# Selective-scan readout: skip term and Y evacuation moved between engines

A Trainium2 kernel in raw Bass, reviewed for correctness before it was run.

## The reference

~~~python
import numpy as np
import jax
import jax.numpy as jnp
def _softmax(x, axis=-1):
    return jax.nn.softmax(x, axis=axis)
def _gelu(x):
    return jax.nn.gelu(x, approximate=True)
def _silu(x):
    return jax.nn.silu(x)
def _sigmoid(x):
    return jax.nn.sigmoid(x)
def _layernorm(x, axis=-1, eps=1e-05):
    m = jnp.mean(x, axis=axis, keepdims=True)
    v = jnp.var(x, axis=axis, keepdims=True)
    return (x - m) / jnp.sqrt(v + eps)
def _scatter_add(tgt, idx, src, axis=0):
    return tgt.at[idx].add(src)
def _segment_sum(src, seg, n):
    return jax.ops.segment_sum(src, seg, n)
kernel_name = 'mk_conv_attn_hybrid_d2_conv_nhwc768_r2_c5be90'
def setup_inputs(seed: int=0):
    np.random.seed(seed)
    _w = jnp.asarray
    def _rec_inputs():
        import jax
        import jax.numpy as jnp
        _gk = jax.random.key(seed)
        x = -0.0004039 + 1 * jax.random.normal(jax.random.fold_in(_gk, 1), (4, 32, 32, 384), jnp.float32)
        return x
    x = _rec_inputs()
    def _L0_conv_setup():
        import jax, jax.numpy as jnp
        import numpy as np
        B_, H_, W_, DM = (4, 32, 32, 384)
        DI = int(0.5 * DM)
        N = 16
        R = -(-DM // 16)
        K = 4
        def selective_scan(xs, dts, As, Bs, Cs, Dsk):
            u = jnp.moveaxis(xs, -1, 0)
            d = jnp.moveaxis(dts, -1, 0)
            Bt = jnp.moveaxis(Bs, -1, 0)
            Ct = jnp.moveaxis(Cs, -1, 0)
            def step(h, inp):
                u_t, d_t, B_t, C_t = inp
                dA = jnp.exp(d_t[..., None] * As)
                h = h * dA + (d_t * u_t)[..., None] * B_t[:, :, None, :]
                y = jnp.einsum('bkcn,bkn->bkc', h, C_t)
                return (h, y)
            h0 = jnp.zeros(u.shape[1:] + (As.shape[-1],), u.dtype)
            _, ys = jax.lax.scan(step, h0, (u, d, Bt, Ct))
            ys = jnp.moveaxis(ys, 0, -1)
            return ys + Dsk[None, :, :, None] * xs
        key = jax.random.key(seed)
        ks = jax.random.split(key, 8)
        s = lambda i, shape, sc=0.02: jax.random.normal(ks[i], shape, jnp.float32) * sc
        return dict(x=jax.random.normal(ks[0], (B_, H_, W_, DM), jnp.float32), in_proj_w=s(1, (2 * DI, DM)), conv_w=s(2, (DI, 1, 3, 3)), conv_b=jnp.zeros((DI,), jnp.float32), x_proj_w=s(3, (K, R + 2 * N, DI)), dt_projs_w=s(4, (K, DI, R)), dt_projs_b=s(5, (K, DI)), A_logs=jnp.log(jnp.tile(jnp.arange(1, N + 1, dtype=jnp.float32)[None, :], (K * DI, 1))), Ds=jnp.ones((K * DI,), jnp.float32), out_norm_g=jnp.ones((DI,), jnp.float32), out_norm_b=jnp.zeros((DI,), jnp.float32), out_proj_w=s(6, (DM, DI)))
    _L0_conv_all = _L0_conv_setup()
    _L0_conv_in = {k: v for k, v in _L0_conv_all.items() if k in ('in_proj_w', 'conv_w', 'conv_b', 'x_proj_w', 'dt_projs_w', 'dt_projs_b', 'A_logs', 'Ds', 'out_norm_g', 'out_norm_b', 'out_proj_w')}
    del _L0_conv_all
    def _L1_attn_setup():
        import jax, jax.numpy as jnp
        import numpy as np
        NUM_HEADS = 12
        key = jax.random.key(seed)
        k1, k2, k3 = jax.random.split(key, 3)
        B, N, C = (2, 2048, 384)
        x = jax.random.normal(k1, (B, N, C), dtype=jnp.float32)
        w_qkv = jax.random.normal(k2, (C, 3 * C), dtype=jnp.float32) * 0.02
        b_qkv = jnp.zeros((3 * C,), dtype=jnp.float32)
        w_proj = jax.random.normal(k3, (C, C), dtype=jnp.float32) * 0.02
        b_proj = jnp.zeros((C,), dtype=jnp.float32)
        return {'x': x, 'w_qkv': w_qkv, 'b_qkv': b_qkv, 'w_proj': w_proj, 'b_proj': b_proj}
    _L1_attn_all = _L1_attn_setup()
    _L1_attn_in = {k: v for k, v in _L1_attn_all.items() if k in ('w_qkv', 'b_qkv', 'w_proj', 'b_proj')}
    del _L1_attn_all
    def _L1_ffn_setup():
        import jax, jax.numpy as jnp
        import numpy as np
        import math
        SQRT_2_OVER_PI = math.sqrt(2.0 / math.pi)
        def gelu(x):
            return x * 0.5 * (1.0 + jnp.tanh(SQRT_2_OVER_PI * (x + 0.044715 * x * x * x)))
        key = jax.random.key(seed)
        ks = jax.random.split(key, 6)
        B, S, D, M, E = (8, 256, 384, 1536, 8)
        return {'x': jax.random.normal(ks[0], (B, S, D), dtype=jnp.float32), 'router_w': jax.random.normal(ks[1], (D, E), dtype=jnp.float32) * (1.0 / np.sqrt(D)), 'w1': jax.random.normal(ks[2], (E, D, M), dtype=jnp.float32) * (1.0 / np.sqrt(D)), 'b1': jax.random.normal(ks[3], (E, M), dtype=jnp.float32) * 1e-06, 'w2': jax.random.normal(ks[4], (E, M, D), dtype=jnp.float32) * (1.0 / np.sqrt(M)), 'b2': jax.random.normal(ks[5], (E, D), dtype=jnp.float32) * 1e-06}
    _L1_ffn_all = _L1_ffn_setup()
    _L1_ffn_in = {k: v for k, v in _L1_ffn_all.items() if k in ('router_w', 'w1', 'b1', 'w2', 'b2')}
    del _L1_ffn_all
    return {'x': x, 'L0_conv_in_proj_w': _L0_conv_in['in_proj_w'], 'L0_conv_conv_w': _L0_conv_in['conv_w'], 'L0_conv_conv_b': _L0_conv_in['conv_b'], 'L0_conv_x_proj_w': _L0_conv_in['x_proj_w'], 'L0_conv_dt_projs_w': _L0_conv_in['dt_projs_w'], 'L0_conv_dt_projs_b': _L0_conv_in['dt_projs_b'], 'L0_conv_A_logs': _L0_conv_in['A_logs'], 'L0_conv_Ds': _L0_conv_in['Ds'], 'L0_conv_out_norm_g': _L0_conv_in['out_norm_g'], 'L0_conv_out_norm_b': _L0_conv_in['out_norm_b'], 'L0_conv_out_proj_w': _L0_conv_in['out_proj_w'], 'L1_attn_w_qkv': _L1_attn_in['w_qkv'], 'L1_attn_b_qkv': _L1_attn_in['b_qkv'], 'L1_attn_w_proj': _L1_attn_in['w_proj'], 'L1_attn_b_proj': _L1_attn_in['b_proj'], 'L1_ffn_router_w': _L1_ffn_in['router_w'], 'L1_ffn_w1': _L1_ffn_in['w1'], 'L1_ffn_b1': _L1_ffn_in['b1'], 'L1_ffn_w2': _L1_ffn_in['w2'], 'L1_ffn_b2': _L1_ffn_in['b2']}
def reference(x, L0_conv_in_proj_w, L0_conv_conv_w, L0_conv_conv_b, L0_conv_x_proj_w, L0_conv_dt_projs_w, L0_conv_dt_projs_b, L0_conv_A_logs, L0_conv_Ds, L0_conv_out_norm_g, L0_conv_out_norm_b, L0_conv_out_proj_w, L1_attn_w_qkv, L1_attn_b_qkv, L1_attn_w_proj, L1_attn_b_proj, L1_ffn_router_w, L1_ffn_w1, L1_ffn_b1, L1_ffn_w2, L1_ffn_b2):
    import jax
    import jax.numpy as jnp
    def _L0_conv_ref(x, in_proj_w, conv_w, conv_b, x_proj_w, dt_projs_w, dt_projs_b, A_logs, Ds, out_norm_g, out_norm_b, out_proj_w):
        import jax, jax.numpy as jnp
        import numpy as np
        B_, H_, W_, DM = (4, 32, 32, 384)
        DI = int(0.5 * DM)
        N = 16
        R = -(-DM // 16)
        K = 4
        def selective_scan(xs, dts, As, Bs, Cs, Dsk):
            u = jnp.moveaxis(xs, -1, 0)
            d = jnp.moveaxis(dts, -1, 0)
            Bt = jnp.moveaxis(Bs, -1, 0)
            Ct = jnp.moveaxis(Cs, -1, 0)
            def step(h, inp):
                u_t, d_t, B_t, C_t = inp
                dA = jnp.exp(d_t[..., None] * As)
                h = h * dA + (d_t * u_t)[..., None] * B_t[:, :, None, :]
                y = jnp.einsum('bkcn,bkn->bkc', h, C_t)
                return (h, y)
            h0 = jnp.zeros(u.shape[1:] + (As.shape[-1],), u.dtype)
            _, ys = jax.lax.scan(step, h0, (u, d, Bt, Ct))
            ys = jnp.moveaxis(ys, 0, -1)
            return ys + Dsk[None, :, :, None] * xs
        B, H, W, _ = x.shape
        L = H * W
        xz = x @ in_proj_w.T
        xh, z = jnp.split(xz, 2, axis=-1)
        xc = jnp.transpose(xh, (0, 3, 1, 2))
        xc = jax.lax.conv_general_dilated(xc, conv_w, (1, 1), 'SAME', feature_group_count=DI)
        xc = jax.nn.silu(xc + conv_b[None, :, None, None])
        x_flat = xc.reshape(B, DI, L)
        x_t = jnp.transpose(xc, (0, 1, 3, 2)).reshape(B, DI, L)
        x_hwwh = jnp.stack([x_flat, x_t], 1)
        xs = jnp.concatenate([x_hwwh, jnp.flip(x_hwwh, -1)], 1)
        x_dbl = jnp.einsum('bkdl,kcd->bkcl', xs, x_proj_w)
        dts, Bs, Cs = jnp.split(x_dbl, [R, R + N], axis=2)
        dts = jnp.einsum('bkrl,kdr->bkdl', dts, dt_projs_w)
        dts = jax.nn.softplus(dts + dt_projs_b[None, :, :, None])
        As = -jnp.exp(A_logs).reshape(K, DI, N)
        out_y = selective_scan(xs, dts, As, Bs, Cs, Ds.reshape(K, DI))
        inv_y = jnp.flip(out_y[:, 2:4], -1)
        wh_y = jnp.transpose(out_y[:, 1].reshape(B, DI, W, H), (0, 1, 3, 2)).reshape(B, DI, L)
        invwh_y = jnp.transpose(inv_y[:, 1].reshape(B, DI, W, H), (0, 1, 3, 2)).reshape(B, DI, L)
        y = out_y[:, 0] + inv_y[:, 0] + wh_y + invwh_y
        y = jnp.transpose(y, (0, 2, 1)).reshape(B, H, W, DI)
        mu = y.mean(-1, keepdims=True)
        var = y.var(-1, keepdims=True)
        y = (y - mu) / jnp.sqrt(var + 1e-05) * out_norm_g + out_norm_b
        y = y * jax.nn.silu(z)
        return y @ out_proj_w.T
    def _L1_attn_ref(x, w_qkv, b_qkv, w_proj, b_proj):
        import jax, jax.numpy as jnp
        import numpy as np
        NUM_HEADS = 12
        B, N, C = x.shape
        H = NUM_HEADS
        D = C // H
        qkv = (x @ w_qkv + b_qkv).reshape(B, N, 3, H, D).transpose(2, 0, 3, 1, 4)
        q, k, v = (qkv[0], qkv[1], qkv[2])
        attn = jnp.einsum('bhnd,bhmd->bhnm', q, k) / jnp.sqrt(jnp.float32(D))
        out = jnp.einsum('bhnm,bhmd->bhnd', attn, v)
        out = out.transpose(0, 2, 1, 3).reshape(B, N, C)
        return out @ w_proj + b_proj
    def _L1_ffn_ref(x, router_w, w1, b1, w2, b2):
        import jax, jax.numpy as jnp
        import numpy as np
        import math
        SQRT_2_OVER_PI = math.sqrt(2.0 / math.pi)
        def gelu(x):
            return x * 0.5 * (1.0 + jnp.tanh(SQRT_2_OVER_PI * (x + 0.044715 * x * x * x)))
        B, S, D = x.shape
        E = router_w.shape[1]
        T = B * S
        C = T // E
        xf = x.reshape(T, D)
        router_logits = xf @ router_w
        router_probs = jax.nn.softmax(router_logits, axis=-1)
        expert_gate = jnp.max(router_probs, axis=-1)
        expert_index = jnp.argmax(router_probs, axis=-1)
        expert_mask = jax.nn.one_hot(expert_index, E, dtype=xf.dtype)
        position_in_expert = (jnp.cumsum(expert_mask, axis=0) * expert_mask).astype(jnp.int32)
        expert_mask = expert_mask * (position_in_expert < C).astype(xf.dtype)
        expert_mask_flat = jnp.sum(expert_mask, axis=-1)
        expert_gate = expert_gate * expert_mask_flat
        combine = (expert_gate * expert_mask_flat)[:, None, None] * jax.nn.one_hot(expert_index, E, dtype=xf.dtype)[:, :, None] * jax.nn.one_hot(position_in_expert, C, dtype=xf.dtype)
        dispatch = (combine != 0).astype(xf.dtype)
        expert_inputs = jnp.einsum('td,tec->ecd', xf, dispatch)
        h = gelu(jnp.einsum('ecd,edm->ecm', expert_inputs, w1) + b1[:, None, :])
        expert_outputs = gelu(jnp.einsum('ecm,emd->ecd', h, w2) + b2[:, None, :])
        out = jnp.einsum('ecd,tec->td', expert_outputs, combine)
        return out.reshape(B, S, D)
    def _gn(v, G=32, eps=1e-05):
        B_, H_, W_, C_ = v.shape
        g = v.reshape(B_, H_, W_, G, C_ // G)
        m = jnp.mean(g, axis=(1, 2, 4), keepdims=True)
        s = jnp.var(g, axis=(1, 2, 4), keepdims=True)
        return ((g - m) / jnp.sqrt(s + eps)).reshape(v.shape)
    def _ln_c(v, eps=1e-06):
        m = jnp.mean(v, axis=-1, keepdims=True)
        s = jnp.var(v, axis=-1, keepdims=True)
        return (v - m) / jnp.sqrt(s + eps)
    def _ln_t(v, eps=1e-05):
        m = jnp.mean(v, axis=-1, keepdims=True)
        s = jnp.var(v, axis=-1, keepdims=True)
        return (v - m) / jnp.sqrt(s + eps)
    def _to_tokens(v):
        B_, H_, W_, C_ = v.shape
        return v.reshape(B_, H_ * W_, C_)
    def _from_tokens(t, like):
        return t.reshape(like.shape)
    x = x + _L0_conv_ref(_gn(x), L0_conv_in_proj_w, L0_conv_conv_w, L0_conv_conv_b, L0_conv_x_proj_w, L0_conv_dt_projs_w, L0_conv_dt_projs_b, L0_conv_A_logs, L0_conv_Ds, L0_conv_out_norm_g, L0_conv_out_norm_b, L0_conv_out_proj_w)
    t = _to_tokens(x)
    t = t + _L1_attn_ref(_ln_t(t), L1_attn_w_qkv, L1_attn_b_qkv, L1_attn_w_proj, L1_attn_b_proj)
    t = t + _L1_ffn_ref(_ln_t(t), L1_ffn_router_w, L1_ffn_w1, L1_ffn_b1, L1_ffn_w2, L1_ffn_b2)
    x = _from_tokens(t, x)
    return x
_drawn_inputs = setup_inputs
def setup_inputs(seed=0):
    import zlib
    import numpy as np
    out = dict(_drawn_inputs(seed))
    spreads = {'L0_conv_conv_b': (0.0, 0.1),
     'L0_conv_Ds': (1.0, 0.6),
     'L0_conv_out_norm_g': (1.0, 0.6),
     'L0_conv_out_norm_b': (0.0, 0.724),
     'L1_attn_b_qkv': (0.0, 0.1),
     'L1_attn_b_proj': (0.0, 0.1)}
    factors = {'L0_conv_conv_w': 3.257,
     'L0_conv_x_proj_w': 64.0,
     'L0_conv_dt_projs_w': 64.0,
     'L0_conv_dt_projs_b': 195.129,
     'L0_conv_A_logs': 64.0,
     'L1_ffn_b1': 200.0,
     'L1_ffn_b2': 200.0}
    for name, (base, spread) in spreads.items():
        noise = np.random.default_rng([zlib.crc32(name.encode()), seed]).standard_normal(out[name].shape)
        drawn = base * np.exp(spread * noise) if base else spread * noise
        out[name] = jnp.asarray(drawn.astype(out[name].dtype))
    for name, factor in factors.items():
        out[name] = (out[name] * factor).astype(out[name].dtype)
    return out
~~~

## The kernel before

This version passed the check below.

Parts that the change does not touch are left out, as marked.

~~~python
from contextlib import ExitStack
import concourse.bass as bass
from concourse import mybir
ALU = mybir.AluOpType
ACT = mybir.ActivationFunctionType
AX = mybir.AxisListType
F32 = mybir.dt.float32
BF16 = mybir.dt.bfloat16
U32 = mybir.dt.uint32
B, HW, C, DI, N, R, K = 4, 32, 384, 192, 16, 24, 4
S = HW * HW
T = B * S
P = 128
CT = C // P
H2 = P // 2
J = DI // H2
NP = B // 2
NQ = NP * 2 * J
OJ = 2 * J
PART = 3
DR = 2 * R
SR = 2 * N
BR = PART * SR
UN = 2 * N
HALF = S // 2
HALVES = 2 * OJ
FETCH_AT = 5
RING = 8
DRING = 2
HRING = 8
LAG = 5
ON_POOL = (1, 4, 7, 10, 13)
LEAD = 4
XRING = 5
PADW = HW + 2
TAPS, PE_TAPS = 9, 4
FILLS = 3 * J
IN_P = 2 * J
MADE = 4
NT = T // P
TB = S // P
NH = 12
HD = C // NH
E, M = 8, 1536
MT = M // P
CAP = T // E
CPT = CAP // P
GRP = 32
A_LOG_MAX = 84.0
DROPPED = 100000.0
CW = C + 2
TURN_AT = 1
# ... lines 53 to 69 left out
POOL_UNITS = [u for u in range(UN) if u % N in ON_POOL]
VEC_UNITS = UN - len(POOL_UNITS)
assert VEC_UNITS % DRING == 0
FILL_ORDER = [("in", im, j) for im in range(2) for j in range(J)] + [("conv", 0, j) for j in range(J)]
# ... lines 74 to 88 left out
class Region:
    def __init__(self, arena, start, end):
        self.arena, self.at, self.end = arena, start, end
    def take(self, *dims, dtype=F32, rows=P):
# ... lines 93 to 105 left out
def hybrid_block_kernel(nc, a, out):
    with ExitStack() as ctx:
        def sem(name):
            return ctx.enter_context(nc.semaphore(name))
        bc_dram = nc.dram_tensor("bc_parts", (2 * NP, BR, 2, 2, S), BF16, kind="Internal").ap()
        dl_dram = nc.dram_tensor("delta", (2 * NQ, P, S), F32, kind="Internal").ap()
        du_dram = nc.dram_tensor("delta_x", (2 * NQ, P, S), F32, kind="Internal").ap()
        b_dram = nc.dram_tensor("b_rows", (2 * NP, 2, SR, S), F32, kind="Internal").ap()
        z_dram = nc.dram_tensor("z_scratch", (NP, P, J, S), F32, kind="Internal").ap()
        slot_in = nc.dram_tensor("slot_in", (E * CAP, CW), F32, kind="Internal").ap()
        tok_dram = nc.dram_tensor("tokens", (T, C), F32, kind="Internal").ap()
        COLS = 53200
        arena = ctx.enter_context(nc.sbuf_tensor("arena", [P, COLS], F32))
        ALWAYS = 3700
        XY = ALWAYS + NQ * S
        BCD = XY + 8 * S
        PRO = XY + 12 * S
# ... lines 123 to 136 left out
        dlt, dux = rb.take(2, S), rb.take(2, S)
        ra = Region(arena, XY, PRO)
        xt = ra.take(2, CT, S)
        w_in, conv_w = ra.take(CT, 2, J, P), ra.take(J, TAPS)
        gn_sel, gn_back = ra.take(CT, GRP), ra.take(CT, P)
        bst, mv, chan = ra.take(B, CT, 2, 6), ra.take(B, CT, 2), ra.take(B, CT, 2)
        gst, gaff, caff = ra.take(B, 4), ra.take(B, 2), ra.take(B, CT, 2)
        xproj_w = ra.take(K, J, P)
        rest = ra.take(S)
        rw = Region(arena, PRO, COLS)
        z_sb, xpad, conv_diag = rw.take(J, S), rw.take(J, PADW, PADW), rw.take(J, PE_TAPS, P)
        tap_sum = rw.take(2, S)
        parts = rw.take(2, PART, S, dtype=BF16)
        rows = rw.take(2, S)
        MAKE = rw.at
        d_mk, u_mk = rw.take(MADE, S), rw.take(MADE, S)
        xt_far = Region(arena, MAKE, MAKE + 2 * CT * S).take(2, CT, S)
        blank = Region(arena, MAKE + 2 * CT * S, MAKE + 2 * MADE * S).take(CPT, CW)
        BLANK_FROM = 2 * CT - MADE
        w_mk = [xy[:, NQ - 2:NQ], tap_sum]
        rs = Region(arena, BCD, COLS)
        xin, decay = rs.take(XRING, S), rs.take(DRING, S)
        c_sb, hst = rs.take(RING, S), rs.take(HRING, S)
        tok = Region(arena, XY, XY + NT * C).take(NT, C)
        R4 = XY + NT * C
        r4 = Region(arena, R4, COLS)
        w_out, mean_w = r4.take(J, C), r4.take(P)
        z4, yt, ysq, yg, rst4 = r4.take(J, HALF), r4.take(J, HALF), r4.take(J, HALF), r4.take(J, HALF), r4.take(HALF)
        x2 = Region(arena, XY - NT * CW, XY).take(NT, CW)
        r5 = Region(arena, R4 + CT * M, COLS)
        xn5, xnT = r5.take(2, C + 1), r5.take(CT, S)
        w_kv, w_qT, w_p = r5.take(CT, 2 * C), r5.take(CT, C), r5.take(CT, C)
        bkv, head_mask, rt_w = r5.take(2, C), r5.take(C), r5.take(CT, E)
        x2T = r5.take(2, CT, P)
        gram, w_row = r5.take(CT, C + 1), r5.take(C)
        x2_cur = r5.take(TB, C)
        bd, w_eff = r5.take(CT, P), r5.take(CT, C)
        m_sb, xk = gram[:, :, 0:C], w_eff
        brow, bproj = r5.take(C), r5.take(C)
        bst5, mv5, rstd5 = r5.take(TB, 6), r5.take(TB, 2), r5.take(TB, 1)
        logit, hot, cpos, tot, run, rank8 = (r5.take(NT, E) for _ in range(6))
        tri = r5.take(P)
# ... lines 179 to 195 left out
        ps = ctx.enter_context(nc.psum_tensor("ps", [P, 8, 512], F32))
        def pair_of_banks(b):
            return ps[:, b:b + 2, :].rearrange("p b c -> p (b c)")
        FILL_PS = [pair_of_banks(0), pair_of_banks(2)]
        DT_PS = [pair_of_banks(4), pair_of_banks(6)]
        def fill_slot(what, a, j):
            return FILL_PS[FILL_ORDER.index((what, a, j)) % 2]
        B_PS = [pair_of_banks(0), pair_of_banks(2)]
        C_PS, Y_PS = pair_of_banks(4), pair_of_banks(6)
        OP_PAIR, OP_BACK, OP_SEEN = (2, 4, 6, 4), (8, 4, 8, 4), 8
# ... lines 206 to 210 left out
        zs_ok, z_st = sem("z_gated"), sem("z_stored")
        token_ok = sem("token_numbers")
        pool_set, dve_c = sem("pool_set"), sem("dve_chain")
        a_cut, a_exp, setup = sem("a_clamped"), sem("a_exp"), sem("dve_setup")
        chan_ok, grp_ok, gaff_ok, caff_ok, xn_ok = (sem(n) for n in ("channel_stats", "group_sums", "group_affine", "channel_affine", "xn_ready"))
        ip_ok, ev_free, xh_ok, xT_ok = sem("slot_filled"), sem("slot_free"), sem("xh_padded"), sem("x_by_columns")
        xp_ok, hi_ok, mid_ok, split_ok = (sem(n) for n in ("xproj_filled", "split_hi", "split_mid", "split_steps"))
        conv_ok = sem("taps_added")
        bc_st, bc_ld = [sem("bc_stored0"), sem("bc_stored1")], sem("bc_loaded")
        ab_ok, dm_st = sem("abs_ready"), [sem(f"delta_stored{i}") for i in range(MADE)]
        dl_ld, du_ld = [sem("delta_in0"), sem("delta_in1")], [sem("delta_x_in0"), sem("delta_x_in1")]
        rows_ok, rows_st, in_ok = sem("rows_copied"), [sem("rows_stored0"), sem("rows_stored1")], sem("input_on_pool")
        b_ld = [sem(f"b_row{i}") for i in range(XRING)]
        dt_ok, dtev_ok, lost_ok, ln_ok = (sem(n) for n in ("dt_filled", "dt_evacuated", "lost_part", "ln_ready"))
        d_ok, du_ok, pd_ok = sem("delta_ready"), sem("delta_x_ready"), sem("delta_uncorrected")
        u_ok, w_ok = sem("u_ready"), sem("w_ready")
        b_ok, c_ok, c_free, dec_ok = (sem(n) for n in ("b_spread", "c_spread", "c_copied", "decay_ready"))
        p1_ok, sc_ok, p2_ok, ya_ok, yev_ok = (sem(n) for n in ("input_ready", "scanned", "readout_ready", "y_added", "y_evacuated"))
        ld4, ld_t, ld_z, yt_ok, mean_ok, yc_ok, sq_ok, var_ok, yn_ok, af_ok, yg_ok, op_ok, ta_ok = (sem(n) for n in (
            "ld_w4", "ld_tokens", "ld_z", "yt_ready", "mean_filled", "centred", "squared", "var_filled", "normed",
            "affine_done", "gated", "outproj_filled", "tokens_added"))
        ld5, xn5_ok, tp_ok, tpc_ok, gr_ok, gc_ok, xk_ok, xkc_ok, vk_ok, bd_ok, m_ok, mc_ok, we_ok, wec_ok, bro_ok = (sem(n) for n in (
            "ld_w5", "tokens_normed", "turned", "turned_copied", "gram_added", "gram_copied", "xk_filled", "xk_copied", "vk_added", "vk_masked",
            "m_filled", "m_copied", "weff_filled", "weff_copied", "bias_row"))
        at_ok, ta2_ok, x2_ok, t2_ok, t2c_ok, lg_ok, lgc_ok = (sem(n) for n in (
            "attn_filled", "attn_added", "x2_ready", "x2_turned", "x2_turned_copied", "logits_filled", "logits_copied"))
        x2s_ok = sem("x2_stored")
        passed = sem("passed")
        gvar_ok, gstd_ok, std_ok = sem("group_var"), sem("group_std"), sem("std_ready")
        tvar_ok, tstd_ok = sem("token_var"), sem("token_std")
        shift_ok, rexp_ok, hot_ok, cum_ok, idx_ok = (sem(n) for n in ("logits_shifted", "router_exp", "one_hot", "cumsum_filled", "slots_ready"))
        zero_st, scat, ld_w, ld_xe, ld_b2 = sem("zeros_stored"), sem("scattered"), [sem("ld_set0"), sem("ld_set1")], sem("ld_slots"), sem("ld_b2")
        xt_ok, xtc_ok, h_ok, hg_ok, o_ok, ob_ok, og_ok, yo_st = (sem(n) for n in (
            "slots_turned", "slots_turned_copied", "h_filled", "h_gelu", "o_filled", "o_biased", "o_gelu", "rows_scattered"))
        meta_ok, res_ld, fin_ok = sem("slot_owner"), sem("residuals_in"), sem("final_ready")
        tok_st, out_st = sem("tokens_kept"), sem("tokens_out")
        CONSTS = [
            (ident, "ident"), (ones, "ones"), (a_neg, "a_logs"), (dt_bias, "dt_bias"), (d_two, "ds"),
            (conv_b, "conv_b"), (norm_g, "norm_g"), (norm_b, "norm_b"),
            (b1_col, "b1"), (bq_col, "bq"), (sel_lhs, "sel"), (dt_w[0:DR], "dt_w"),
            (conv_w, "conv_w"), (xproj_w, "xproj_w"),
        ]
        LD_C = 16 * len(CONSTS)
        PLACED = 16 * 2 * PART
# ... lines 255 to 258 left out
        def _(sp):
# ... lines 260 to 317 left out
            def b_row(q, u):
                dr, n = divmod(u, N)
                x = q * len(POOL_UNITS) + pool_units(u)
                if x >= XRING:
                    old_q, old = divmod(x - XRING, len(POOL_UNITS))
                    sp.wait_ge(sc_ok, old_q * UN + POOL_UNITS[old] + 3)
                for im in range(2):
                    sp.dma_start(xin[H2 * im:H2 * im + H2, x % XRING],
# ... lines 326 to 332 left out
            for U in range(NQ * UN):
# ... lines 334 to 339 left out
                if U % (J * UN) == N and J * UN <= U < 3 * J * UN:
                    sp.wait_ge(c_ok, U - N)
                    load_bc(U // (J * UN) + 1)
            sp.wait_ge(yev_ok, NQ)
            sp.dma_start(w_out, a["w_out"]).then_inc(ld4, 16)
            sp.dma_start(mean_w, a["mean_w"]).then_inc(ld4, 16)
# ... lines 346 to 387 left out
        def _(pool):
# ... lines 389 to 395 left out
            def by_columns(p, j):
                pool.wait_ge(ev_free, p * FILLS + (IN_P + j + 1))
                nc.gpsimd.tensor_copy(xy[:, p * OJ + (J + j), :].rearrange("p (w h) -> p w h", h=HW),
                                      xy[:, p * OJ + j, :].rearrange("p (h w) -> p w h", w=HW)).then_inc(xT_ok, 1)
            for p in range(NP):
                for j in range(J):
                    by_columns(p, j)
            def make_input(q, u):
                dr, x = u // N, pool_units(u)
                pool.wait_ge(du_ld[dr], q * 16 + 16)
                pool.wait_ge(b_ld[x % XRING], q * (32 * len(POOL_UNITS) // XRING) + 32 * (x // XRING + 1))
                nc.gpsimd.tensor_tensor(xin[:, x % XRING], xin[:, x % XRING], dux[:, dr], ALU.mult).then_inc(in_ok, 1)
            def read_outs(q, last):
                for u in range(0, UN, 2):
                    dr, n = divmod(u, N)
                    U = q * UN + u
# ... lines 412 to 419 left out
                    h, c = u % HRING, u % RING
                    nc.gpsimd.tensor_tensor(hst[:, h:h + 2], hst[:, h:h + 2], c_sb[:, c:c + 2], ALU.mult).then_inc(p2_ok, 2)
            for u in range(LEAD):
                if u in POOL_UNITS:
# ... lines 424 to 458 left out
        def _(act):
# ... lines 460 to 467 left out
            def in_proj_out(im, j):
# ... lines 469 to 472 left out
                nc.scalar.activation(xpad[lo:lo + H2, j, 1:1 + HW, 1:1 + HW],
                                     slot[lo:lo + H2].rearrange("p (h w) -> p h w", w=HW), ACT.Copy).then_inc(xh_ok, 1)
                if p:
                    act.wait_ge(z_st, 32 * p)
                nc.scalar.activation(z_sb[zlo:zlo + H2, j], slot[zlo:zlo + H2], ACT.Copy).then_inc(ev_free, 1)
            def silu_z(p):
                act.wait_ge(ev_free, p * FILLS + IN_P)
                nc.scalar.activation(z_sb.rearrange("p j s -> p (j s)"), z_sb.rearrange("p j s -> p (j s)"),
                                     ACT.Silu).then_inc(zs_ok, 1)
            def conv_out(p, j):
                act.wait_ge(conv_ok, p * J + (j + 1))
                nc.scalar.activation(xy[:, p * OJ + j, :], fill_slot("conv", p, j), ACT.Silu, bias=conv_b[:, j:j + 1]).then_inc(ev_free, 1)
            def split_hi(p, k):
                x = p * K + k
# ... lines 487 to 491 left out
                slot = fill_slot("x", p, k)
                nc.scalar.activation(rows[0:H2 + SR, k % 2], slot[0:H2 + SR], ACT.Copy).then_inc(rows_ok, 1)
                nc.scalar.activation(parts[H2:P, k % 2, 0], slot[H2:P], ACT.Copy).then_inc(hi_ok, 1)
            def split_mid(p, k):
                act.wait_ge(split_ok, 2 * (p * K + k) + 1)
                nc.scalar.activation(parts[H2:P, k % 2, 1], rest[H2:P], ACT.Copy).then_inc(mid_ok, 1)
            def dt_out(p, i):
                k, j, q, dr = half_of(p, i)
# ... lines 500 to 506 left out
                nc.scalar.activation(u_mk[:, m % MADE], DT_PS[m % 2], ACT.Abs, bias=bias).then_inc(ab_ok, 1)
                nc.scalar.activation(d_mk[:, m % MADE], DT_PS[m % 2], ACT.Identity, bias=bias).then_inc(dtev_ok, 1)
            def exp_abs(p, i):
                m = p * HALVES + i
                act.wait_ge(ab_ok, m + 1)
                nc.scalar.activation(u_mk[:, m % MADE], u_mk[:, m % MADE], ACT.Exp, scale=-1.0).then_inc(u_ok, 1)
            def one_more(p, i):
                m = p * HALVES + i
                act.wait_ge(u_ok, m + 1)
                if m >= 2:
                    act.wait_ge(pd_ok, m - 1)
                nc.scalar.activation(w_mk[p][:, m % 2], u_mk[:, m % MADE], ACT.Identity, bias=ones[:, 0:1]).then_inc(w_ok, 1)
            def log_w(p, i):
                m = p * HALVES + i
# ... lines 521 to 534 left out
            for p in range(NP):
# ... lines 536 to 545 left out
                if p == 0:
                    in_proj_out(2, 1)
                split_mid(p, 0)
                for s in range(HALVES + 1):
                    if s < HALVES:
                        dt_out(p, s)
                        exp_abs(p, s)
                        if s % 2 == 0:
                            one_more(p, s)
                    if s >= 1:
                        log_w(p, s - 1)
                    k, n = s // J + 1, s // J + 2
                    if k < K and s % J == 0:
                        split_hi(p, k)
                    if k < K and s % J == 1:
                        split_mid(p, k)
                    if p == 0 and s % J == 1:
                        in_proj_out(2 + n // J, n % J)
            def units(q, first, last):
                for u in range(UN):
                    dr, n = divmod(u, N)
                    U = q * UN + u
                    if n == 0:
                        act.wait_ge(dl_ld[dr], q * 16 + 16)
                    held = u - 2 if n in ON_POOL else decay_before(u)
                    dst = B_PS[u % 2] if n in ON_POOL else decay[:, decay_slot(u)]
                    if not (first and held < 0):
                        act.wait_ge(sc_ok, q * UN + (held + 3))
                        settled(act)
                    nc.scalar.activation(dst, dlt[:, dr], ACT.Exp,
                                         scale=a_neg[:, q % OJ, dr, n:n + 1]).then_inc(dec_ok, 1)
                    act.wait_ge(c_ok, U + 1)
                    act.wait_ge(p2_ok, U + 1)
                    nc.scalar.activation(c_sb[:, u % RING], C_PS, ACT.Copy).then_inc(c_free, 1)
            act.wait_ge(z_st, 32 * NP)
            act.wait_ge(pd_ok, NP * HALVES)
            act.wait_ge(split_ok, 2 * K * NP)
            act.wait_ge(setup, 2)
            units(0, True, False)
            with nc.scalar.Fori(1, NQ - 1) as q:
                units(q, False, False)
            units(NQ - 1, False, True)
            with nc.scalar.Fori(0, 2 * NP) as c:
                for j in range(J):
                    act.wait_ge(yc_ok, c * J + (j + 1))
                    act.wait_ge(var_ok, 1 + c)
                    nc.scalar.activation(ysq[:, j], yt[:, j], ACT.Square).then_inc(sq_ok, 1)
                act.wait_ge(var_ok, 1 + c + 1)
                nc.scalar.activation(rst4, ps[:, 1, :], ACT.Sqrt, bias=eps_col).then_inc(std_ok, 1)
                for j in range(J):
                    act.wait_ge(yn_ok, c * J + (j + 1))
                    nc.scalar.activation(yt[:, j], yt[:, j], ACT.Identity, bias=norm_b[:, j:j + 1],
                                         scale=norm_g[:, j:j + 1]).then_inc(af_ok, 1)
            act.wait_ge(tvar_ok, 1)
            nc.scalar.activation(trstd.rearrange("p i s -> p (i s)"), tstat[:, :, 1], ACT.Sqrt, bias=eps_col).then_inc(tstd_ok, 1)
            def turned(b, i):
                act.wait_ge(tp_ok, b * TB + (2 + i + 1))
                act.wait_ge(at_ok, 1 + b * TB)
                nc.scalar.activation(xnT[:, :, i * P:(i + 1) * P],
                                     ps[:, i % 2, 0:C].rearrange("p (t c) -> p t c", t=CT), ACT.Copy).then_inc(tpc_ok, 1)
            def x2_turned(b, i, bank):
                act.wait_ge(t2_ok, b * TB + (i + 2))
                act.wait_ge(lg_ok, b * TB + (i + 1))
                nc.scalar.activation(x2T[:, i % 2], ps[:, bank, 0:C].rearrange("p (t c) -> p t c", t=CT),
                                     ACT.Copy).then_inc(t2c_ok, 1)
            def logits_out(b):
                act.wait_ge(lg_ok, b * TB + (2 + TB))
                settled(act)
                nc.scalar.activation(logit[:, bass.ts(b, TB), :], ps[:, 7, C:C + TB * E].rearrange("p (i e) -> p i e", e=E),
                                     ACT.Copy).then_inc(lgc_ok, 1)
            def image(b, first):
                for s in range(TB + 1):
                    if s < TB:
# ... lines 619 to 623 left out
                act.wait_ge(gr_ok, b * TB + (2 + TB))
                nc.scalar.activation(gram, ps[:, 2:5, 0:C + 1], ACT.Copy).then_inc(gc_ok, 1)
                for t in range(CT):
                    act.wait_ge(m_ok, b * CT + (t + 1))
# ... lines 628 to 646 left out
            def slots_turned(e, s):
                for t in range(CT):
                    act.wait_ge(xt_ok, e * CT + (t + 1))
                    nc.scalar.activation(xeT[:, s, t], ps[:, t, :], ACT.Copy).then_inc(xtc_ok, 1)
            def expert(e, s, first, last):
                for m in range(MT):
                    act.wait_ge(h_ok, e * MT + (m + 1))
# ... lines 654 to 674 left out
        def _(pe):
# ... lines 676 to 764 left out
            for p in range(NP):
                for j in range(J):
                    conv(p, j)
                    if p == 0 and j == 0:
                        group_back(3)
                if p == 0:
                    in_proj(2, 0)
                x_proj(p, 0)
                if p == 0:
                    in_proj(2, 1)
                for s in range(HALVES):
                    delta_product(p, s)
                    k, n = s // J + 1, s // J + 2
                    if k < K and s % J == 0:
                        x_proj(p, k)
                    if p == 0 and s % J == 1:
                        in_proj(2 + n // J, n % J)
            def spread(q, u, m, dst):
                dr, n = divmod(u, N)
                for h in range(2):
                    mm = pe.matmul(dst[:, h * 512:(h + 1) * 512], sel_lhs[0:BR, n],
                                   bc[0:BR, q % OJ // J, dr, m, h * 512:(h + 1) * 512], start=True, stop=True)
                return mm
            def add_y(q, u):
                if u == 0 and not (isinstance(q, int) and q == 0):
                    pe.wait_ge(yev_ok, q)
                pe.wait_ge(p2_ok, q * UN + (u + 1 + RING))
                for h in range(2):
                    mm = pe.matmul(Y_PS[:, h * 512:(h + 1) * 512], ident, hst[:, u % HRING, h * 512:(h + 1) * 512],
                                   start=(u == 0), stop=(u == UN - 1))
                mm.then_inc(ya_ok, 1)
            def add_trailing_y(q, u, first):
                if u >= LAG:
                    add_y(q, u - LAG)
                elif not first:
                    add_y(q - 1, UN - LAG + u)
            def tile_steps(q, first, last):
                if not first and not last:
                    pe.wait_ge(bc_ld, 16 * ((q + 1) // J + 1))
                for u in range(UN):
                    dr, n = divmod(u, N)
                    U = q * UN + u
                    if n not in ON_POOL:
                        pe.wait_ge(sc_ok, U + 1)
                        spread(q, u, 0, B_PS[u % 2]).then_inc(b_ok, 1)
                    pe.wait_ge(c_free, U + 1)
                    spread(q, u, 1, C_PS).then_inc(c_ok, 1)
                    add_trailing_y(q, u, first)
            pe.wait_ge(ev_free, NP * FILLS)
            pe.wait_ge(bc_ld, 2 * 16)
# ... lines 815 to 888 left out
            def router_step(b, s):
                if s >= 1:
                    logits(b, s - 1)
                if s < TB:
                    turn_x2(b, s, 7)
            def image(b, first):
                for s in range(TB + 2):
                    if s < TB:
# ... lines 897 to 919 left out
                for t in range(CT):
                    pe.matmul(ps[:, 2 + t, 0:C], bd[:, t], w_p[:, t], start=True, stop=True).then_inc(m_ok, 1)
                pe.wait_ge(mc_ok, b + 1)
                for t in range(CT):
# ... lines 924 to 931 left out
                for i in range(TB):
                    if i >= 2:
                        pe.wait_ge(ta2_ok, 1 + b * TB + (i - 1))
                    for t in range(CT):
                        pe.matmul(ps[:, 3 + i % 2, 0:C], xnT[:, t, i * P:(i + 1) * P], w_eff[:, t], start=(t == 0), stop=False)
                    pe.matmul(ps[:, 3 + i % 2, 0:C], ones[0:1], brow[0:1], start=False, stop=True).then_inc(at_ok, 1)
            image(0, True)
            with nc.tensor.Fori(1, B) as b:
# ... lines 940 to 947 left out
            pe.matmul(ps[:, 0, 0:NT * E], tri, hot.rearrange("p i e -> p (i e)"), start=True, stop=True)
            pe.matmul(ps[:, 1, 0:NT * E], ones, hot.rearrange("p i e -> p (i e)"), start=True, stop=True).then_inc(cum_ok, 1)
            pe.wait_ge(idx_ok, 1)
            def turn_slots(e):
# ... lines 952 to 987 left out
        def _(dve):
# ... lines 989 to 1012 left out
            def group_affine(im):
                dve.wait_ge(gstd_ok, im + 1)
                chain.link(nc.vector.reciprocal(gaff[0:GRP, im, 0:1], gaff[0:GRP, im, 0:1]))
                nc.vector.scalar_tensor_tensor(out=gaff[0:GRP, im, 1:2], in0=gst[0:GRP, im, 0:1], scalar=-1.0,
                                               in1=gaff[0:GRP, im, 0:1], op0=ALU.mult, op1=ALU.mult).then_inc(gaff_ok, 1)
            def channel_affine(im):
                dve.wait_ge(caff_ok, im + 1)
# ... lines 1020 to 1039 left out
            def add_taps(p, j):
                slot = fill_slot("conv", p, j)
                dve.wait_ge(ip_ok, emptied("conv", p, j) + 1)
                nc.vector.tensor_tensor(slot, slot, tap_sum[:, (p * J + j) % 2], ALU.add).then_inc(conv_ok, 1)
            def split_rest(p, k):
                x = p * K + k
# ... lines 1046 to 1052 left out
            def lost_part(p, i):
# ... lines 1054 to 1060 left out
                else:
                    dve.wait_ge(w_ok, m // 2 + 1)
                nc.vector.scalar_tensor_tensor(out=u, in0=w, scalar=-1.0, in1=u, op0=ALU.add, op1=ALU.subtract).then_inc(lost_ok, 1)
            def finish(p, i):
                k, j, q, dr = half_of(p, i)
# ... lines 1066 to 1068 left out
                nc.vector.scalar_tensor_tensor(out=d, in0=d, scalar=0.0, in1=w_mk[p][:, m % 2],
                                               op0=ALU.max, op1=ALU.add).then_inc(pd_ok, 1)
                dve.wait_ge(pd_ok, m + 1)
                nc.vector.tensor_tensor(d, d, u, ALU.subtract).then_inc(d_ok, 1)
                if k == 1:
                    dve.wait_ge(xT_ok, (p + 1) * J)
                dve.wait_ge(d_ok, m + 1)
                nc.vector.tensor_tensor(u, d, xy[:, q, :], ALU.mult).then_inc(du_ok, 1)
            channel_sums(0, xt[:, 0], ld_x[0], 16)
            group_var(0)
# ... lines 1079 to 1089 left out
            for j in range(J):
                for tap in range(PE_TAPS):
                    nc.vector.tensor_scalar(conv_diag[:, j, tap], ident, conv_w[:, j, tap:tap + 1], None, ALU.mult)
            nc.vector.tensor_tensor(d_sum.rearrange("p q one -> p (q one)"), d_two[:, 0], d_two[:, 1], ALU.add).then_inc(setup, 1)
            group_var(2)
            channel_sums(3, xt_far[:, 1], ld_far[1], 16)
# ... lines 1096 to 1108 left out
            dve.wait_ge(a_exp, 1)
            nc.vector.tensor_scalar(a_neg, a_neg, -1.0, None, ALU.mult).then_inc(setup, 1)
            for p in range(NP):
                if p:
                    for j in range(J):
                        taps(p, j)
                        add_taps(p, j)
                split_rest(p, 0)
                split_lo(p, 0)
                for s in range(HALVES + 1):
                    if s < HALVES:
                        lost_part(p, s)
                    k = s // J + 1
                    if k < K and s % J == 0:
                        split_rest(p, k)
                    if s >= 1:
                        finish(p, s - 1)
                    if k < K and s % J == 1:
                        split_lo(p, k)
            def evacuate_y(q):
                dve.wait_ge(ya_ok, q * UN + (UN + HRING))
                nc.vector.scalar_tensor_tensor(out=xy[:, q, :], in0=xy[:, q, :], scalar=d_sum[:, q % OJ, :], in1=Y_PS,
                                               op0=ALU.mult, op1=ALU.add).then_inc(yev_ok, 1)
            def scans(q, first, last):
                for u in range(UN):
                    dr, n = divmod(u, N)
                    U = q * UN + u
                    if n == 0:
                        dve.wait_ge(du_ld[dr], q * 16 + 16)
                    if u == LAG and not first:
                        evacuate_y(q - 1)
                    h, slot = hst[:, u % HRING], B_PS[u % 2]
                    if n in ON_POOL:
                        f, x = slot, xin[:, pool_units(u) % XRING]
                        dve.wait_ge(in_ok, q * len(POOL_UNITS) + (pool_units(u) + 1))
                        dve.wait_ge(dec_ok, U + 1)
                    else:
                        f, x = decay[:, decay_slot(u)], slot
                        seen = q * VEC_UNITS + (u - pool_units(u) + 1)
                        dve.wait_ge(b_ok, seen)
                        nc.vector.tensor_tensor(x, x, dux[:, dr], ALU.mult).then_inc(p1_ok, 1)
                        dve.wait_ge(p1_ok, seen)
                        dve.wait_ge(dec_ok, U + 1)
                    dve.wait_ge(ya_ok, U + 1)
                    if dr:
                        h, f, x = h[:, ::-1], f[:, ::-1], x[:, ::-1]
                    nc.vector.tensor_tensor_scan(h, f, x, 0.0, ALU.mult, ALU.add).then_inc(sc_ok, 1)
            for i in range(MADE):
                dve.wait_ge(dm_st[i], NP * HALVES // MADE * 32)
            for k in range(2):
                dve.wait_ge(bc_st[k], K * NP // 2 * PLACED)
                dve.wait_ge(rows_st[k], K * NP // 2 * 16)
            scans(0, True, False)
            with nc.vector.Fori(1, NQ - 1) as q:
                scans(q, False, False)
            scans(NQ - 1, False, True)
            evacuate_y(NQ - 1)
            dve.wait_ge(yev_ok, NQ)
            def add_orders(c):
                p, h = c // 2, c % 2
                dve.wait_ge(yg_ok, 1 + c * J)
                for j in range(J):
                    nc.vector.tensor_tensor(yt[:, j].rearrange("p (h w) -> p h w", w=HW),
                                            xy[:, p * OJ + j, :].rearrange("p (h w) -> p h w", w=HW)[:, bass.ts(h, HW // 2), :],
                                            xy[:, p * OJ + (J + j), :].rearrange("p (w h) -> p h w", h=HW)[:, bass.ts(h, HW // 2), :],
                                            ALU.add).then_inc(yt_ok, 1)
            def centre(c):
                dve.wait_ge(mean_ok, c + 1)
                for j in range(J):
                    nc.vector.tensor_tensor(yt[:, j], yt[:, j], ps[:, 0, :], ALU.subtract).then_inc(yc_ok, 1)
            def scale_down(c):
                dve.wait_ge(std_ok, c + 1)
                chain.link(nc.vector.reciprocal(rst4, rst4))
                for j in range(J):
                    nc.vector.tensor_tensor(yt[:, j], yt[:, j], rst4, ALU.mult).then_inc(yn_ok, 1)
            def gate_y(c):
                dve.wait_ge(ld_z, c * 16 + 16)
                dve.wait_ge(op_ok, 1 + c * 8)
                for j in range(J):
                    dve.wait_ge(af_ok, c * J + (j + 1))
                    nc.vector.tensor_tensor(yg[:, j], yt[:, j], z4[:, j], ALU.mult).then_inc(yg_ok, 1)
            def add_tokens(c, tiles):
                first = (c // 2) * (2 * TB) + (c % 2) * 4
                lo, n = min(tiles), len(tiles)
                for i in tiles:
                    for r in range(2):
                        dve.wait_ge(op_ok, 1 + c * 8 + (2 * i + r + 1))
                        row = tok[:, first + r * TB + i, :]
                        nc.vector.tensor_tensor(row, row, ps[:, op_bank(i, r), 0:C], ALU.add).then_inc(ta_ok, 1)
                dve.wait_ge(ta_ok, c * 8 + (OP_SEEN + 2 * (lo + n)))
                settled(dve)
# ... lines 1200 to 1236 left out
            def attend(b, g):
                for i in range(4 * g, 4 * g + 4):
                    dve.wait_ge(at_ok, 1 + b * TB + (i + 1))
                    row = tok[:, b * TB + i, :]
                    nc.vector.tensor_tensor(row, row, ps[:, 3 + i % 2, 0:C], ALU.add).then_inc(ta2_ok, 1)
            def stats(b, g):
                dve.wait_ge(ta2_ok, 1 + b * TB + (4 * g + 4))
# ... lines 1244 to 1251 left out
            def normalise(b, g):
# ... lines 1253 to 1256 left out
                for i in range(4 * g, 4 * g + 4):
                    nc.vector.tensor_scalar(x2_cur[:, i], tok[:, b * TB + i, :], mv5[:, i, 0:1], rstd5[:, i],
                                            ALU.subtract, ALU.mult).then_inc(x2_ok, 1)
            chain.link(nc.vector.memset(xn5[:, :, C:C + 1], 1.0))
            def token_norm(b, i):
                dve.wait_ge(gr_ok, b * TB + (i + 1))
                nc.vector.tensor_scalar(xn5[:, i % 2, 0:C], tok[:, b * TB + i, :], tstat[:, b * TB + i, 0:1],
                                        trstd[:, b * TB + i, :], ALU.subtract, ALU.mult).then_inc(xn5_ok, 1)
            def image(b, last):
                for i in range(2, TB):
# ... lines 1267 to 1275 left out
                dve.wait_ge(vk_ok, b + 1)
                nc.vector.tensor_tensor(bd.rearrange("p t c -> p (t c)"), ps[:, 6, 0:C], head_mask, ALU.mult).then_inc(bd_ok, 1)
                dve.wait_ge(we_ok, b * (CT + 1) + 1)
                nc.vector.tensor_tensor(brow[0:1], ps[0:1, 2, 0:C], bproj[0:1], ALU.add).then_inc(bro_ok, 1)
                attend(b, 0)
                stats(b, 0)
# ... lines 1282 to 1298 left out
            dve.wait_ge(dve_c, v)
            nc.vector.scalar_tensor_tensor(out=hot, in0=logit, scalar=0.0, in1=rank8, op0=ALU.is_ge, op1=ALU.mult).then_inc(shift_ok, 1)
            dve.wait_ge(shift_ok, 1)
            chain.link(nc.vector.tensor_reduce(best, hot, AX.X, ALU.max))
# ... lines 1303 to 1321 left out
            chain.link(nc.vector.tensor_scalar(keep, keep, -DROPPED, DROPPED, ALU.mult, ALU.add))
            nc.vector.tensor_tensor(slot_s, pos, keep, ALU.add).then_inc(idx_ok, 1)
            def owners(e, s):
                dve.wait_ge(ld_xe, e * 16 + 16)
# ... lines 1326 to 1328 left out
            def expert(e, s, last):
                for i in range(CPT):
# ... lines 1331 to 1335 left out
                    nc.vector.tensor_tensor(y_pre[:, i % 2], ps[:, 6 + i % 2, 0:C],
                                            b2_bc[:, e, :], ALU.add).then_inc(ob_ok, 1)
                    dve.wait_ge(og_ok, 1 + e * CPT + (i + 1))
                    dve.wait_ge(meta_ok, e + 1)
                    dve.wait_ge(res_ld, e * (16 * CPT) + 16 * CPT)
                    nc.vector.scalar_tensor_tensor(out=yo[:, i], in0=yo[:, i], scalar=g_slot[:, s, i:i + 1], in1=res[:, i],
                                                   op0=ALU.mult, op1=ALU.add).then_inc(fin_ok, 1)
                    if i == TURN_AT and not last:
                        owners(e + 1, 1 - s)
# ... lines 1345 to 1351 left out
def _layouts(i):
# ... lines 1353 to 1404 left out
    d["head_mask"] = np.tile((pp[:, None] // HD == pp[None] // HD).astype(f) / np.sqrt(f(HD)), (1, CT))
# ... lines 1406 to 1408 left out
def kernel(**inputs):
# ... lines 1410 to 1415 left out
    for name, v in _layouts({k: np.asarray(v) for k, v in inputs.items()}).items():
# ... lines 1417 to 1419 left out
        aps[name] = nc.dram_tensor(f"in_{name}", v.shape, dt, kind="ExternalInput").ap()
    out = nc.dram_tensor("out_0", (T, C), F32, kind="ExternalOutput").ap()
# ... lines 1422 to 1425 left out
~~~

## The change

The D·x skip term becomes a diagonal fp32 matmul that opens each tile's accumulation group in `Y_PS`, so evacuation is a plain copy. ScalarE now builds the diagonal in `d_diag`, copies `Y_PS` back into `xy`, and increments `yev_ok`. This takes one full-width pass per tile off VectorE, which is busy with the scans.

~~~diff
--- before.py
+++ after.py
@@ -156,8 +156,9 @@
         w_mk = [xy[:, NQ - 2:NQ], tap_sum]
         rs = Region(arena, BCD, COLS)
         xin, decay = rs.take(XRING, S), rs.take(DRING, S)
         c_sb, hst = rs.take(RING, S), rs.take(HRING, S)
+        d_diag = Region(arena, COLS - P, COLS).take(P)
         tok = Region(arena, XY, XY + NT * C).take(NT, C)
         R4 = XY + NT * C
         r4 = Region(arena, R4, COLS)
         w_out, mean_w = r4.take(J, C), r4.take(P)
@@ -225,8 +226,9 @@
         d_ok, du_ok, pd_ok = sem("delta_ready"), sem("delta_x_ready"), sem("delta_uncorrected")
         u_ok, w_ok = sem("u_ready"), sem("w_ready")
         b_ok, c_ok, c_free, dec_ok = (sem(n) for n in ("b_spread", "c_spread", "c_copied", "decay_ready"))
         p1_ok, sc_ok, p2_ok, ya_ok, yev_ok = (sem(n) for n in ("input_ready", "scanned", "readout_ready", "y_added", "y_evacuated"))
+        diag_ok = sem("d_diagonal")
         ld4, ld_t, ld_z, yt_ok, mean_ok, yc_ok, sq_ok, var_ok, yn_ok, af_ok, yg_ok, op_ok, ta_ok = (sem(n) for n in (
             "ld_w4", "ld_tokens", "ld_z", "yt_ready", "mean_filled", "centred", "squared", "var_filled", "normed",
             "affine_done", "gated", "outproj_filled", "tokens_added"))
         ld5, xn5_ok, tp_ok, tpc_ok, gr_ok, gc_ok, xk_ok, xkc_ok, vk_ok, bd_ok, m_ok, mc_ok, we_ok, wec_ok, bro_ok = (sem(n) for n in (
@@ -560,14 +562,22 @@
                     if k < K and s % J == 1:
                         split_mid(p, k)
                     if p == 0 and s % J == 1:
                         in_proj_out(2 + n // J, n % J)
+            def skip_weights(q):
+                nc.scalar.activation(d_diag, ident, ACT.Identity, scale=d_sum[:, q % OJ, :]).then_inc(diag_ok, 1)
+            def evacuate_y(q):
+                act.wait_ge(ya_ok, q * UN + (UN + HRING))
+                nc.scalar.activation(xy[:, q, :], Y_PS, ACT.Copy).then_inc(yev_ok, 1)
             def units(q, first, last):
                 for u in range(UN):
                     dr, n = divmod(u, N)
                     U = q * UN + u
                     if n == 0:
                         act.wait_ge(dl_ld[dr], q * 16 + 16)
+                    if u == LAG and not first:
+                        evacuate_y(q - 1)
+                        skip_weights(q)
                     held = u - 2 if n in ON_POOL else decay_before(u)
                     dst = B_PS[u % 2] if n in ON_POOL else decay[:, decay_slot(u)]
                     if not (first and held < 0):
                         act.wait_ge(sc_ok, q * UN + (held + 3))
@@ -580,12 +590,14 @@
             act.wait_ge(z_st, 32 * NP)
             act.wait_ge(pd_ok, NP * HALVES)
             act.wait_ge(split_ok, 2 * K * NP)
             act.wait_ge(setup, 2)
+            skip_weights(0)
             units(0, True, False)
             with nc.scalar.Fori(1, NQ - 1) as q:
                 units(q, False, False)
             units(NQ - 1, False, True)
+            evacuate_y(NQ - 1)
             with nc.scalar.Fori(0, 2 * NP) as c:
                 for j in range(J):
                     act.wait_ge(yc_ok, c * J + (j + 1))
                     act.wait_ge(var_ok, 1 + c)
@@ -787,12 +799,16 @@
                 return mm
             def add_y(q, u):
                 if u == 0 and not (isinstance(q, int) and q == 0):
                     pe.wait_ge(yev_ok, q)
+                if u == 0:
+                    pe.wait_ge(diag_ok, q + 1)
+                    for h in range(2):
+                        pe.matmul(Y_PS[:, h * 512:(h + 1) * 512], d_diag, xy[:, q, h * 512:(h + 1) * 512], start=True, stop=False)
                 pe.wait_ge(p2_ok, q * UN + (u + 1 + RING))
                 for h in range(2):
                     mm = pe.matmul(Y_PS[:, h * 512:(h + 1) * 512], ident, hst[:, u % HRING, h * 512:(h + 1) * 512],
-                                   start=(u == 0), stop=(u == UN - 1))
+                                   start=False, stop=(u == UN - 1))
                 mm.then_inc(ya_ok, 1)
             def add_trailing_y(q, u, first):
                 if u >= LAG:
                     add_y(q, u - LAG)
@@ -1124,20 +1140,14 @@
                     if s >= 1:
                         finish(p, s - 1)
                     if k < K and s % J == 1:
                         split_lo(p, k)
-            def evacuate_y(q):
-                dve.wait_ge(ya_ok, q * UN + (UN + HRING))
-                nc.vector.scalar_tensor_tensor(out=xy[:, q, :], in0=xy[:, q, :], scalar=d_sum[:, q % OJ, :], in1=Y_PS,
-                                               op0=ALU.mult, op1=ALU.add).then_inc(yev_ok, 1)
             def scans(q, first, last):
                 for u in range(UN):
                     dr, n = divmod(u, N)
                     U = q * UN + u
                     if n == 0:
                         dve.wait_ge(du_ld[dr], q * 16 + 16)
-                    if u == LAG and not first:
-                        evacuate_y(q - 1)
                     h, slot = hst[:, u % HRING], B_PS[u % 2]
                     if n in ON_POOL:
                         f, x = slot, xin[:, pool_units(u) % XRING]
                         dve.wait_ge(in_ok, q * len(POOL_UNITS) + (pool_units(u) + 1))
@@ -1161,9 +1171,8 @@
             scans(0, True, False)
             with nc.vector.Fori(1, NQ - 1) as q:
                 scans(q, False, False)
             scans(NQ - 1, False, True)
-            evacuate_y(NQ - 1)
             dve.wait_ge(yev_ok, NQ)
             def add_orders(c):
                 p, h = c // 2, c % 2
                 dve.wait_ge(yg_ok, 1 + c * J)
~~~

## The check

The check is the build for the chip, then a run in the instruction-level simulator with its race detector on. The run must end, and the outputs must be finite and agree with the reference within bounds. The ways it can end:

A. it passes
B. a data race: two accesses to the same memory (SBUF, PSUM or DRAM) that nothing orders, a PSUM bank conflict among them
C. a semaphore race: a wait that different increments can meet, or an increment or clear that is not ordered with a wait and can change what the wait sees
D. deadlock or hang: instructions wait on each other for ever, whether the build finds the cycle, the simulator stops, or the run times out
E. NaN or inf turns up in an output or on the way
F. wrong values: finite, but they differ from the reference by more than the check allows
G. a read of memory that was never written or still holds another tile's data, or an access out of bounds
H. the build refuses the kernel: no space, an operand or instruction that the hardware rules do not allow, or a check of the builder such as low-precision accumulation
I. the chip stops the program with an error

## The review, before the run

**Space for `d_diag`.** With S=1024, J=3 and NQ=12, XY = 3700+12288 = 15988, BCD = 24180 and PRO = 28276.
- The scan region takes 5+2+8+8 = 23 rows from BCD and ends at 47732.
- The prologue region reaches MAKE = 43520, and `u_mk` and `blank` stay within 51712.
- `d_diag` occupies 53072..53200, clear of both.
- The `r5` tiles shown end near 51929, and hidden takes may go further. The later-phase loads shown follow `sp.wait_ge(yev_ok, NQ)`, which is after the last read of `d_diag`.

**`d_diag`, ACT writes and PE reads.** RAW is ordered by `pe.wait_ge(diag_ok, q + 1)`. Increments are one before `units(0, ...)` and one at `u == LAG` of each tile 1..11, twelve in all, and PE waits for 1..12. For WAR, `skip_weights(q)` follows `evacuate_y(q - 1)`. That call waits for `ya_ok` at (q-1)·32+40, so every add of tile q-1 is done, and the diagonal matmul precedes those adds on PE.

**`d_sum`.** DVE writes it with the first `setup` increment. ACT waits for `setup` 2 before `skip_weights(0)`.

**`xy[:, q]`, a new PE read.**
- Row-order tiles come from `conv_out`, covered by `pe.wait_ge(ev_free, NP * FILLS)`.
- Column-order tiles come from Pool's `by_columns`. PE should already have waited on `xT_ok` for the x projections of the column directions. That line is not shown, but x_proj needs the same data.
- Tiles 10 and 11 double as `w_mk[0]`. The column copies replace that content before the p=1 projection reads it.
- ACT's overwrite of `xy[:, q]` waits on `ya_ok`, which follows the PE read.
- DVE's earlier reads in `finish` are ordered through scan, Pool, PE and `ya_ok`.

**`Y_PS`, banks 6 and 7.** PE opens tile q only after `yev_ok` reaches q, so ACT's read of q-1 is finished. For q=0 the banks were `DT_PS[1]`. ACT reaches `skip_weights(0)` after its own DT evacuations and after `pd_ok`, so `diag_ok` orders this too. Each half is one bank: the diagonal matmul uses `start=True`, every identity matmul uses `start=False`, and the last has `stop`. By the Trainium skill's PSUM page, the start clears the written bits of the whole bank on the quadrants written, which is wanted here.

**Deadlock.** This is the place that deserves the least trust, because ACT is in order and now blocks at u=5.
- It waits for add (q-1, 31), which PE issues at step u=4 after the C spread.
- That spread needs `c_free` only through u=3, and ACT has also copied u=4 by then.
- The add needs Pool's pair (30, 31), which needs scans 30 and 31 of q-1. Their decays were issued long before.
- Pool's lookahead is bounded by `LEAD`, and its B rows depend on older scans.
- PE blocks on `yev_ok` and `diag_ok` only at u=5, after emitting that step's B and C spreads. ACT then evacuates, builds the diagonal and continues.
- The last five adds need nothing further from ACT, so the final `evacuate_y(NQ - 1)` completes. No cycle is found.

**What DVE loses.** It no longer waits for all adds at u=5. Its `hst` reuse keeps its own `dve.wait_ge(ya_ok, U + 1)`, which covers add U-8 in a ring of eight. Before `add_orders` it still waits for `yev_ok` NQ, now a true cross-engine wait.

**After the scan.** The `tok` load overwrites `dlt`, `dux` and `bc`. ACT's last exponent precedes its last `yev_ok`. The DVE, Pool and PE reads precede `ya_ok`.

**Instruction forms.** ACT already takes a `[P,1]` pointer scale indexed by `q % OJ`. `Copy` from a two-bank PSUM pair is already used for `C_PS`. PE already uses a loop-indexed moving operand (`bc`), though in bf16. Here it is fp32, which leaves a small build risk.

**Numerics.** out[m,n] = Σ_k ident[k,m]·d[k]·x[k,n] = d[m]·x[m,n], as before. Only fp32 rounding order differs, so a router near-tie flipping is a small risk. All operands are finite.

Chances: A 88%, B 4%, C 1%, D 2%, E 0.5%, F 2%, G 0.5%, H 1.5%, I 0.5%.

Forecast: A

## The result

The version passed the check. It also gave the right result on a Trainium2 chip.

## An earlier try

An earlier version of this change failed with a data race:

~~~text
RaceCondition: Single-core race (core 0)
WRITE(arena) without proper synchronization with prior op READ(arena) that updates delta_stored0 to 192, but this WRITE only waited on delta_stored0 >= 160. The prior op is SDMA packets on HWDGE queue of SP (qSPDynamicHW) engines 0,1,2,3,4,5,6,7,8,9,10,11,12,13,14,15 (#138 on engine 0).
Prior Instruction I-260 :  SP DMACopy wait:S[delta_x_ready]>=21 out=[dt.float32@delta_x_set+2228224:[[1024, 128], [1, 1024]]] in=[dt.float32@arena_set+47616:[[53200, 128], [1, 1024]]] queue=qSPDynamicHW mode=Copy oob_is_err=True cce_op=AluOpType.bypass single_packet=False ant_dge_precooked=True  update:S[delta_stored0]+=16
Current Instruction I-1901 : ACT Activation wait:S[dve_setup]>=2 out=[dt.float32@arena_set+47732:[[53200, 128], [1, 128]]] in=[dt.float32@arena_set:[[53200, 128], [1, 128]], 0, dt.float32@arena_set+461:[[53200, 128], [1, 1]], 0] func=ActivationFunctionType.Identity  update:S[d_diagonal]++1
~~~

From that version to this one:

~~~diff
--- before.py
+++ after.py
@@ -151,19 +151,19 @@
         MAKE = rw.at
         d_mk, u_mk = rw.take(MADE, S), rw.take(MADE, S)
         xt_far = Region(arena, MAKE, MAKE + 2 * CT * S).take(2, CT, S)
         blank = Region(arena, MAKE + 2 * CT * S, MAKE + 2 * MADE * S).take(CPT, CW)
         BLANK_FROM = 2 * CT - MADE
         w_mk = [xy[:, NQ - 2:NQ], tap_sum]
         rs = Region(arena, BCD, COLS)
         xin, decay = rs.take(XRING, S), rs.take(DRING, S)
         c_sb, hst = rs.take(RING, S), rs.take(HRING, S)
-        d_diag = rs.take(P)
+        d_diag = Region(arena, COLS - P, COLS).take(P)
         tok = Region(arena, XY, XY + NT * C).take(NT, C)
         R4 = XY + NT * C
         r4 = Region(arena, R4, COLS)
         w_out, mean_w = r4.take(J, C), r4.take(P)
         z4, yt, ysq, yg, rst4 = r4.take(J, HALF), r4.take(J, HALF), r4.take(J, HALF), r4.take(J, HALF), r4.take(HALF)
         x2 = Region(arena, XY - NT * CW, XY).take(NT, CW)
         r5 = Region(arena, R4 + CT * M, COLS)
         xn5, xnT = r5.take(2, C + 1), r5.take(CT, S)
         w_kv, w_qT, w_p = r5.take(CT, 2 * C), r5.take(CT, C), r5.take(CT, C)
~~~

## Why

**Where `d_diag` lives.** The earlier try decides this point. It used `d_diag = rs.take(P)`.
- BCD is 24180, and 5+2+8+8 = 23 rows of 1024 columns put the tile at 47732..47860. That is the address in `out=[dt.float32@arena_set+47732`.
- The prologue's `MAKE` is 43520. `d_mk` covers 43520..47616, so slot 0 of `u_mk` covers 47616..48640. The tile fell inside it.
- SP's last store out of that slot could still be reading it. It takes `delta_stored0` to 192, and ACT "only waited on delta_stored0 >= 160".
- DVE's scan tiles reach the same slot: `hst` runs to 47732. DVE first waits `dve.wait_ge(dm_st[i], NP * HALVES // MADE * 32)`, which is 24 // 4 · 32 = 192. ACT's waits just before the scans are on `z_st`, `pd_ok`, `split_ok` and `setup`, and by the message its earlier waits reached only 160, so a new ACT write there had no such cover.

`Region(arena, COLS - P, COLS).take(P)` puts the tile at 53072..53200, past 51712 where `u_mk` ends. The shown `r5` tiles end at 51929. An ACT wait for 192 on `dm_st[0]` would also order that store (not run).

**`d_diag` over the tiles.** PE reads it after `pe.wait_ge(diag_ok, q + 1)`. ACT makes twelve increments: one before `units(0, True, False)` and one at `u == LAG` in tiles 1 to 11. ACT rewrites the tile only after `evacuate_y(q - 1)`, whose wait of (q-1)·32 + 40 on `ya_ok` covers all adds of the old tile. The diagonal matmul stands before those adds on PE. A second order covers the same matmul: at unit 4 of tile q ACT has passed `act.wait_ge(c_ok, U + 1)`, for a C spread that PE issues after the old tile's diagonal matmul.

**`Y_PS`.** ACT reads the finished tile, and PE reopens the banks only after `pe.wait_ge(yev_ok, q)`. The diagonal matmul has `start=True` in each half, which is one bank, and the identity matmuls have `start=False`. On the chip, keeping `start=(u == 0)` on the identity matmul would overwrite the skip term and give wrong values (not run).

**`xy[:, q]`.** PE's new read comes before ACT's overwrite, because the overwrite waits for `ya_ok`. DVE's later read in `add_orders` is ordered by `dve.wait_ge(yev_ok, NQ)`. With the evacuation off DVE, that line is now a cross-engine wait, and it covers the last tile's evacuation, which ACT makes after all its units.

**No cycle at `u == LAG`.** In code order, PE's step 4 of a tile spreads C for unit 4 and then issues add 31 of the previous tile. PE's step 5 then opens the new group. ACT at unit 5 waits for add 31, having already copied C for units 0 to 4. PE's step 4 needs C copies only through unit 3, so add 31 does not depend on the blocked ACT. If ACT evacuated at unit 3, it would wait before its C copy of unit 3. PE would stop in step 4 at `pe.wait_ge(c_free, U + 1)`, ahead of add 31, and neither would move (not run).

**Numbers.** `ident` scaled per partition by `d_sum` is diagonal, so the fp32 product adds d[m]·x[m,n], as the old VectorE instruction did. Both the check and the chip agreed.

**Not settled.** The runs do not show how wide the error margin is, whether the change saves time, or which of the surrounding waits could be dropped.

## On a chip

The chip run gave the right result, so agreement on hardware is shown for that run. A race that depends on timing could still escape one run; for `Y_PS` the safeguard is the `yev_ok` and `ya_ok` order in the code, since the Trainium skill's PSUM page says the hardware does not arbitrate two engines meeting in one bank and quadrant. Speed on the chip is not shown.

## The review in hindsight

The forecast was right. The deciding step was the placement count: "`d_diag` occupies 53072..53200, clear of both." It compared the new tile with the prologue tiles that share the arena, and not only with the scan tiles. The earlier try failed on exactly that overlap, at 47732.

The deadlock count around `u == LAG` was also sound. It names the add that ACT waits for and shows that PE reaches it without a further C copy.

One step was looser than it had to be. For the column-order tiles the review says PE "should already have waited on `xT_ok`" and leaves it as an inference. The printed code gives a firmer path. DVE passes `dve.wait_ge(xT_ok, (p + 1) * J)` in `finish` for k equal to 1. ACT waits `act.wait_ge(pd_ok, NP * HALVES)` before `skip_weights(0)`, and PE waits for `diag_ok`. That path needs only that a half with k equal to 1 precedes the last half of the second pair; `half_of` is left out, so this stays an inference too, though from fewer assumptions.

## What to carry to other kernels

When a new tile is placed in a hand-managed arena, compare its column range with every region of earlier and later phases that covers those columns, DMA reads still in flight included. When the engine that writes the tile is not the one that waits for the old readers, list that engine's own waits; another engine's wait for the same stores does not by itself cover it. When an evacuation moves to another in-order engine, count which of that engine's later steps the awaited work still needs, and keep a cross-engine wait in front of the old engine's next read.
